# A change to a kernel

A Trainium2 kernel in Tile for eight cores. Each change is traced through the code before it is run; then its result is given, and at the end why.

## The inputs

From the reference program:

~~~python
kernel_name = 'mk_seq_postln_d1_jaxref_r8_49c300'
~~~

The reference program's inputs, by name, type and shape, before any split over the cores:

~~~text
L0_attn_x: bfloat16 [32, 256, 128]
L0_attn_wq: bfloat16 [128, 128]
L0_attn_wk: bfloat16 [128, 128]
L0_attn_wv: bfloat16 [128, 128]
L0_attn_wo: bfloat16 [128, 128]
L0_attn_bo: bfloat16 [128]
L0_ffn_w1_w: bfloat16 [512, 128]
L0_ffn_w1_s: bfloat16 [512]
L0_ffn_w2_w: bfloat16 [512, 128]
L0_ffn_w2_s: bfloat16 [512]
L0_ffn_h1_w: bfloat16 [512, 512]
L0_ffn_h1_s: bfloat16 [512]
L0_ffn_h2_w: bfloat16 [512, 512]
L0_ffn_h2_s: bfloat16 [512]
L0_ffn_w3_w: bfloat16 [128, 512]
L0_ffn_w3_s: bfloat16 [128]
~~~

## The kernel

This version passes the check below.

~~~python
import math
import numpy as np
import ml_dtypes
import concourse.bass as bass
import concourse.tile as tile
from concourse import mybir
from concourse.libnrt import ArmIdentity
from concourse.kernels.custom_comms.operand import get_peer_info
BF = mybir.dt.bfloat16
F32 = mybir.dt.float32
ALU = mybir.AluOpType
ACTF = mybir.ActivationFunctionType
ENG = mybir.EngineType
BRANCH = (ENG.PE, ENG.Activation, ENG.DVE, ENG.Pool, ENG.SP)
NB = 4
T = 256
H = 16
SHIFT = -10.0
DIAG = -14.0
EPS = 1e-5
REC_MIN, REC_MAX = 1e-33, 1e18
POOL_EMUL = (1, 3, 7)
POOL_EMUL_LAST = (1, 3, 5)
def input_shard_spec():
    return {"L0_attn_x": (("core_a", "core_b", "hbm"), None, None)}
def _bf(a):
    return np.asarray(a, np.float32).astype(ml_dtypes.bfloat16)
def _slopes():
    start = 2 ** (-2 ** (-(math.log2(H) - 3)))
    return np.array([start * start ** i for i in range(H)], np.float32).astype(np.float64)
def _split(v):
    hi = _bf(v).astype(np.float64)
    return hi, _bf(np.asarray(v, np.float64) - hi).astype(np.float64)
def _tables():
    s = _slopes()
    pos = np.arange(128)
    fq = np.zeros((128, 2, T))
    fk = np.zeros((128, T))
    for r in range(8):
        b = 16 * r + 8
        fk[b:b + 2, 128:] = pos
        fk[b + 2:b + 4, 128:] = 1
        fk[b + 4:b + 6, :128] = pos - 128
        fk[b + 6:b + 8, :128] = 1
        for g in range(2):
            sh = s[8 * g + r]
            hi, lo = _split(sh)
            fq[b, g, :128], fq[b + 1, g, :128] = -hi, -lo
            fq[b + 2, g, :128], fq[b + 3, g, :128] = _split(sh * (pos - 128) + SHIFT)
            fq[b + 4, g, 128:], fq[b + 5, g, 128:] = hi, lo
            fq[b + 6, g, 128:], fq[b + 7, g, 128:] = _split(-sh * pos + SHIFT)
            fq[b + 6, g, :128] = fq[b + 2, g, 128:] = DIAG
    dist = np.abs(pos[:, None] - pos[None, :])
    e = np.exp(SHIFT - DIAG - s[None, :, None] * dist[:, None, :])
    return _bf(np.concatenate([fk, fq.reshape(128, -1)], 1)), _bf(e.reshape(128, -1))
def kernel(tc, ins, outs):
    nc = tc.nc
    out = outs[0]
    feat_np, e_np = _tables()
    feat_d = nc.inline_tensor(feat_np, name="feat_c")
    e_d = nc.inline_tensor(e_np, name="e_c")
    x = ins["L0_attn_x"]
    with tc.sbuf_pool(name="const", bufs=1) as cp, \
         tc.sbuf_pool(name="work", bufs=1) as wp, \
         tc.psum_pool(name="ps", bufs=1) as pp:
        def mm():
            return pp.tile([128, 512], F32, name="mm", tag="mm", bufs=2)
        def mmb(tag="mm"):
            return pp.tile([128, 1024], BF, name="mmb" + tag, tag=tag, bufs=2)
        def big():
            return pp.tile([128, 2, 512], F32, name="s", tag="s", bufs=2)
        sched = {ENG.PE, ENG.Activation, ENG.DVE, ENG.Pool, ENG.SP}
        ident = cp.tile([128, 128], BF, name="ident")
        mask = cp.tile([128, 8], F32, name="mask")
        wqkvo = cp.tile([128, 4, 128], BF, name="wqkvo")
        xt = cp.tile([128, 8, 128], BF, name="xt")
        feat = cp.tile([128, 3 * T], BF, name="feat")
        ecst = cp.tile([128, H, 128], BF, name="ecst")
        w1T = cp.tile([128, 512], BF, name="w1T")
        w2T = cp.tile([128, 512], BF, name="w2T")
        h1T = cp.tile([128, 4, 512], BF, name="h1T")
        h2T = cp.tile([128, 4, 512], BF, name="h2T")
        h2F = cp.tile([128, 4, 512], BF, name="h2F")
        w3T = cp.tile([128, 4, 128], BF, name="w3T")
        w3n = cp.tile([128, 4, 128], BF, name="w3n")
        wqT = cp.tile([128, H, 16], BF, name="wqT")
        wkT = cp.tile([128, H, 16], BF, name="wkT")
        wvT = cp.tile([128, 128], BF, name="wvT")
        woT = cp.tile([128, 128], BF, name="woT")
        vaug = cp.tile([128, 8, H, 9], BF, name="vaug")
        zero2 = cp.tile([128, 2], F32, name="zero2")
        mhalf = cp.tile([128, 2], F32, name="mhalf")
        warm = cp.tile([128, 1], F32, name="warm")
        zeros = cp.tile([128, 512], BF, name="zeros")
        xb = cp.tile([128, 8, 128], F32, name="xb")
        xT = cp.tile([128, 1024], BF, name="xT")
        qs = cp.tile([128, NB, 2, T], BF, name="qs")
        ks = cp.tile([128, NB, 2, T], BF, name="ks")
        kblk = cp.tile([128, NB, 2, 8, T], BF, name="kblk")
        x1 = cp.tile([128, 8, 128], BF, name="x1")
        x1T = cp.tile([128, 1024], BF, name="x1T")
        y = [cp.tile([128, T], BF, name=f"y{b}") for b in range(NB)]
        every = [cp.tile([128, 8, T], BF, name=f"every{b}") for b in range(NB)]
        bo = cp.tile([128, 128], BF, name="bo")
        srow = {n: cp.tile([128, 512], BF, name=f"srow_{n}") for n in ("w1", "w2", "h2")}
        scol_raw = cp.tile([128, 2, 4], BF, name="scol_raw")
        scol = cp.tile([128, 2, 4], F32, name="scol")
        hA = [cp.tile([128, 4, T], BF, name=f"hA{b}") for b in range(NB)]
        hB = [cp.tile([128, 4, T], BF, name=f"hB{b}") for b in range(NB)]
        hC = [cp.tile([128, 4, T], BF, name=f"hC{b}") for b in range(NB)]
        s3 = cp.tile([128, 128], BF, name="s3")
        recs = cp.tile([128, NB, 2, H], F32, name="recs")
        okay = cp.tile([128, 128], BF, name="okay")
        ones = cp.tile([128, 1], BF, name="ones")
        count = cp.tile([1, 1], mybir.dt.int32, name="count")
        fq = feat[:, T:3 * T].rearrange("p (a c) -> p a c", a=2)
        fk = feat[:, 0:T]
        xr = x.rearrange("b (h p) d -> p (b h) d", p=128)
        er = e_d.rearrange("p (h c) -> p h c", h=H)
        def start():
            nc.sync.dma_start(out=xt[:, 0:2, :], in_=xr[:, 0:2, :])
            nc.scalar.dma_start(out=wqkvo[:, 1, :], in_=ins["L0_attn_wk"][:, :])
            nc.sync.dma_start(out=wqkvo[:, 0, :], in_=ins["L0_attn_wq"][:, :])
            nc.sync.dma_start(out=feat[:], in_=feat_d[:, :])
            nc.sync.dma_start(out=wqkvo[:, 2, :], in_=ins["L0_attn_wv"][:, :])
            nc.sync.dma_start(out=ecst[:, 0:8, :], in_=er[:, 0:8, :])
            nc.sync.dma_start(out=xt[:, 2:4, :], in_=xr[:, 2:4, :])
            nc.sync.dma_start(out=ecst[:, 8:16, :], in_=er[:, 8:16, :])
            nc.sync.dma_start(out=xt[:, 4:8, :], in_=xr[:, 4:8, :])
            nc.sync.dma_start(out=bo[:], in_=ins["L0_attn_bo"][None, :].broadcast_to([128, 128]))
            nc.sync.dma_start(out=wqkvo[:, 3, :], in_=ins["L0_attn_wo"][:, :])
            nc.vector.memset(zeros[:], 0.0)
            nc.vector.memset(warm[:], 0.0)
            nc.scalar.activation(out=warm[:], in_=warm[:], func=ACTF.Exp)
            nc.vector.memset(wkT[:], 0.0)
            nc.vector.memset(wqT[:], 0.0)
            nc.gpsimd.memset(ident[:], 0.0)
            nc.gpsimd.affine_select(out=ident[:], in_=ident[:], compare_op=ALU.not_equal, fill=1.0, base=0,
                                    pattern=[[-1, 128]], channel_multiplier=1)
            nc.gpsimd.memset(mask[:], 1.0)
            nc.gpsimd.affine_select(out=mask[:], in_=mask[:], compare_op=ALU.is_ge, fill=0.0, base=0,
                                    pattern=[[-16, 8]], channel_multiplier=1)
            nc.gpsimd.affine_select(out=mask[:], in_=mask[:], compare_op=ALU.is_ge, fill=0.0, base=15,
                                    pattern=[[16, 8]], channel_multiplier=-1)
            nc.vector.memset(kblk[:, 0, 1], 0.0)
            nc.gpsimd.memset(vaug[:, 0:2], 1.0)
            nc.gpsimd.memset(mhalf[:], -0.5)
            nc.gpsimd.memset(zero2[:], 0.0)
            nc.gpsimd.memset(ones[:], 1.0)
            nc.gpsimd.memset(kblk[:, 1].bitcast(F32), 0.0)
            nc.gpsimd.memset(vaug[:, 2:8], 1.0)
            nc.gpsimd.memset(kblk[:, 2].bitcast(F32), 0.0)
            nc.gpsimd.memset(kblk[:, 3].bitcast(F32), 0.0)
        scale_loads = [(t[:], ins[f"L0_ffn_{n}_s"][None, :].broadcast_to([128, 512])) for n, t in srow.items()]
        scale_loads += [(scol_raw[:, i, :], ins[f"L0_ffn_{n}_s"].rearrange("(m p) -> p m", p=128)) for i, n in enumerate(("h1", "h2"))]
        scale_loads += [(s3[:], ins["L0_ffn_w3_s"][None, :].broadcast_to([128, 128]))]
        scale_loads += [(w3n[:], ins["L0_ffn_w3_w"].rearrange("o (k c) -> o k c", k=4))]
        scale_loads = [scale_loads[i] for i in (0, 1, 3, 4, 2, 5, 6)]
        def scales(n, eng=None):
            for _ in range(n):
                o, i = scale_loads.pop(0)
                (nc.sync if eng is None else eng).dma_start(out=o, in_=i)
        def scale_prep():
            nc.gpsimd.tensor_copy(out=scol[:], in_=scol_raw[:])
        def xb_prep(b):
            nc.gpsimd.tensor_tensor(out=xb[:, 2 * b:2 * b + 2, :], in0=xt[:, 2 * b:2 * b + 2, :],
                                    in1=bo[:][:, None, :].broadcast_to([128, 2, 128]), op=ALU.add)
        def fold(t, s, out=None):
            nc.gpsimd.tensor_tensor(out=t if out is None else out, in0=t, in1=s, op=ALU.mult)
        wload = [(w1T[:], ins["L0_ffn_w1_w"][:, :]), (w2T[:], ins["L0_ffn_w2_w"][:, :])]
        wload += [(t[:, k, :], ins[f"L0_ffn_{n}_w"][:, k * 128:(k + 1) * 128]) for t, n in ((h1T, "h1"), (h2T, "h2")) for k in range(4)]
        wfold = [(w1T[:], srow["w1"][:]), (w2T[:], srow["w2"][:])]
        wfold += [(h2T[:, k, :], srow["h2"][:], h2F[:, k, :]) for k in range(4)]
        def weight_loads(n):
            for _ in range(min(n, len(wload))):
                o, i = wload.pop(0)
                nc.sync.dma_start(out=o, in_=i, transpose=True)
        def weight_folds(n):
            for _ in range(min(n, len(wfold))):
                fold(*wfold.pop(0))
        def load_xT(b0, b1, copy):
            p = mmb()
            n = 2 * (b1 - b0)
            for i in range(n):
                nc.tensor.transpose(p[:, i * 128:(i + 1) * 128], xt[:, 2 * b0 + i, :], ident[:])
            copy(xT[:, b0 * T:b1 * T], p[:, 0:n * 128])
        def proj(b, wT, g0, g1):
            p = mm()
            for g in range(g0, g1):
                nc.tensor.matmul(p[:, (g - g0) * T:(g - g0 + 1) * T], lhsT=wT[:, 8 * g:8 * g + 8, :].rearrange("p a c -> p (a c)"),
                                 rhs=xT[:, b * T:(b + 1) * T], start=True, stop=True)
            return p[:, 0:(g1 - g0) * T].rearrange("p (a c) -> p a c", a=g1 - g0)
        def q_proj(b, g0=0, g1=2):
            p = proj(b, wqT, g0, g1)
            nc.vector.tensor_tensor(out=qs[:, b, g0:g1, :], in0=p, in1=fq[:, g0:g1, :], op=ALU.add)
        def k_proj(b, g0=0, g1=2):
            p = proj(b, wkT, g0, g1)
            nc.vector.tensor_tensor(out=ks[:, b, g0:g1, :], in0=p, in1=fk[:, None, :].broadcast_to([128, g1 - g0, T]), op=ALU.add)
        def k_mask(eng, b, r, g0=0, g1=2):
            eng.tensor_scalar(out=kblk[:, b, g0:g1, r, :], in0=ks[:, b, g0:g1, :], scalar1=mask[:, r:r + 1], scalar2=None, op0=ALU.mult)
        def k_spread(b, g0=0, g1=2, r0=0):
            for r in range(r0, 8):
                nc.sync.dma_start(out=kblk[16 * r:16 * r + 16, b, g0:g1, r, :], in_=ks[16 * r:16 * r + 16, b, g0:g1, :])
        def v_proj(b):
            p = mm()
            for i in range(2):
                nc.tensor.matmul(p[:, i * 128:(i + 1) * 128], lhsT=xT[:, b * T + i * 128:b * T + (i + 1) * 128], rhs=wvT[:], start=True, stop=True)
            nc.vector.tensor_copy(out=vaug[:, 2 * b:2 * b + 2, :, 0:8], in_=p[:, 0:256].rearrange("p (t h d) -> p t h d", t=2, d=8))
        probs = {}
        avs = {}
        banks = {}
        def flip(b):
            return banks[b][:, 384:512].bitcast(BF)
        def scores(n):
            b, hp = divmod(n, 8)
            g, r0 = hp // 4, 2 * (hp % 4)
            s = big()
            for u in range(2):
                for jb in range(2):
                    nc.tensor.matmul(s[:, u, jb * T:(jb + 1) * T], lhsT=kblk[:, b, g, r0 + u, jb * 128:(jb + 1) * 128],
                                     rhs=qs[:, b, g, :], start=True, stop=True)
            p = wp.tile([128, 2, 4, 128], BF, name="p", tag="p", bufs=5)
            if n == 0:
                for u in range(2):
                    nc.scalar.activation(out=p[:, u].rearrange("p b c -> p (b c)"), in_=s[:, u, :], func=ACTF.Exp)
            else:
                nc.scalar.activation(out=p[:].rearrange("p a b c -> p (a b c)"), in_=s[:].rearrange("p a b -> p (a b)"), func=ACTF.Exp)
            probs[n] = p
        def emul(n):
            hp = n % 8
            d = probs[n][:, :, 0:4:3, :]
            if hp in (POOL_EMUL if n < 24 else POOL_EMUL_LAST):
                for u in range(2):
                    nc.gpsimd.tensor_tensor(out=d[:, u], in0=d[:, u], in1=ecst[:, 2 * hp + u, :][:, None, :].broadcast_to([128, 2, 128]), op=ALU.mult)
            else:
                nc.vector.tensor_tensor(out=d, in0=d, in1=ecst[:, 2 * hp:2 * hp + 2, :][:, :, None, :].broadcast_to([128, 2, 2, 128]), op=ALU.mult)
        def av(n):
            b, hp = divmod(n, 8)
            if hp == 0:
                banks[b] = pp.tile([128, 512], F32, name="av", tag="av", bufs=2)
                avs[b] = banks[b][:, 0:288].rearrange("p (i h d) -> p i h d", i=2, h=H)
            p = probs.pop(n)
            for u in range(2):
                h = 2 * hp + u
                for ib in range(2):
                    for jb in range(2):
                        nc.tensor.matmul(avs[b][:, ib, h, 0:9], lhsT=p[:, u, 2 * jb + ib, :], rhs=vaug[:, 2 * b + jb, h, :],
                                         start=(jb == 0), stop=(jb == 1))
        def layernorm_stats(r, n=2, neg=False):
            st = wp.tile([128, 2, 6], F32, name="st", tag="st", bufs=4)
            mv = wp.tile([128, 2, 2], F32, name="mv", tag="mv", bufs=4)
            ve = wp.tile([128, 2], F32, name="ve", tag="ve", bufs=4)
            rs = wp.tile([128, 2], F32, name="rs", tag="rs", bufs=4)
            for i in range(n):
                nc.vector.bn_stats(out=st[:, i, :], in_=r[:, i, :])
            for i in range(n):
                nc.vector.bn_aggr(out=mv[:, i, :], in_=st[:, i, :])
            nc.vector.tensor_scalar(out=ve[:, 0:n], in0=mv[:, 0:n, 1], scalar1=EPS, scalar2=None, op0=ALU.add)
            if neg:
                nm = wp.tile([128, 2], F32, name="nmean", tag="nmean", bufs=3)
                nc.gpsimd.tensor_tensor(out=nm[:], in0=zero2[:], in1=mv[:, :, 0], op=ALU.subtract)
            nc.gpsimd.tensor_tensor(out=rs[:, 0:n], in0=ve[:, 0:n], in1=mhalf[:, 0:n], op=ALU.pow)
            return (mv, rs, nm) if neg else (mv, rs)
        def layernorm_apply(r, mv, rs, dst):
            for i in range(len(dst)):
                nc.vector.tensor_scalar(out=dst[i], in0=r[:, i, :], scalar1=mv[:, i, 0:1], scalar2=rs[:, i:i + 1],
                                        op0=ALU.subtract, op1=ALU.mult)
        def layernorm_apply_act(r, mv, rs, negmean, dst, n=2):
            nm = wp.tile([128, 2], F32, name="nm", tag="nm", bufs=3)
            nc.gpsimd.tensor_tensor(out=nm[:], in0=negmean[:], in1=rs[:], op=ALU.mult)
            for i in range(n):
                nc.scalar.activation(out=dst[i], in_=r[:, i, :], func=ACTF.Identity, scale=rs[:, i:i + 1], bias=nm[:, i:i + 1])
        fin = {}
        def fin_norm(b):
            a = avs.pop(b)
            rec = recs[:, b]
            at = wp.tile([128, 2, H, 8], BF, name="at", tag="at", bufs=2)
            nc.vector.reciprocal(out=rec, in_=a[:, :, :, 8])
            nc.vector.tensor_tensor(out=at[:], in0=a[:, :, :, 0:8], in1=rec[:, :, :, None].broadcast_to([128, 2, H, 8]), op=ALU.mult)
            fin[b] = at
        def fin_transpose(b):
            at = fin.pop(b)
            pt = flip(b)
            for i in range(2):
                nc.tensor.transpose(pt[:, i * 128:(i + 1) * 128], at[:, i, :, :].rearrange("p h d -> p (h d)"), ident[:])
            atT = wp.tile([128, 256], BF, name="atT", tag="atT", bufs=2)
            nc.vector.tensor_copy(out=atT[:], in_=pt[:, 0:256])
            fin[b] = atT
        def fin_proj(b):
            atT = fin.pop(b)
            po = banks[b]
            for i in range(2):
                o = po[:, i * 128:(i + 1) * 128]
                nc.tensor.matmul(o, lhsT=atT[:, i * 128:(i + 1) * 128], rhs=woT[:], start=True, stop=True)
            fin[b] = po
        def fin_out(b):
            fin_proj(b)
            fin_stats(b)
        def fin_stats(b):
            po = fin.pop(b)
            r = wp.tile([128, 2, 128], F32, name="r", tag="r", bufs=2)
            nc.vector.tensor_tensor(out=r[:], in0=po[:, 0:256].rearrange("p (a c) -> p a c", a=2), in1=xb[:, 2 * b:2 * b + 2, :], op=ALU.add)
            fin[b] = (r, *layernorm_stats(r))
        def fin_apply(b):
            r, mv, rs = fin.pop(b)
            layernorm_apply(r, mv, rs, [x1[:, 2 * b + i, :] for i in range(2)])
        def fin_x1T(b, tag=None):
            p = mmb(tag) if tag else flip(b)
            for i in range(2):
                nc.tensor.transpose(p[:, i * 128:(i + 1) * 128], x1[:, 2 * b + i, :], ident[:])
            nc.vector.tensor_copy(out=x1T[:, b * T:(b + 1) * T].rearrange("p (i c) -> p i c", i=2), in_=p[:, 0:256].rearrange("p (c i) -> p i c", i=2))
        def glu_half(b, half, tag="mm"):
            xc = x1T[:, b * T:(b + 1) * T]
            t = wp.tile([128, 512], F32, name="gt", tag="gt", bufs=3)
            a = wp.tile([128, 512], F32, name="ga", tag="ga", bufs=2)
            u = []
            def mms(i, wT):
                if not u and tag == "s":
                    sb = big()
                    u.extend((sb[:, 0], sb[:, 1]))
                if len(u) == i:
                    u.append(pp.tile([128, 512], F32, name=f"u{tag}", tag=tag, bufs=2))
                for m in range(2):
                    mc = (2 * half + m) * 128
                    nc.tensor.matmul(u[i][:, m * T:(m + 1) * T], lhsT=wT[:, mc:mc + 128], rhs=xc, start=True, stop=True)
            def gate():
                mms(0, w1T)
                if tag == "s":
                    mms(1, w2T)
                nc.scalar.activation(out=t[:], in_=u[0][:, :], func=ACTF.Tanh, scale=0.5)
            def value():
                mms(1, w2T)
            def multiply():
                nc.vector.scalar_tensor_tensor(out=a[:], in0=t[:], scalar=1.0, in1=u[0][:, :], op0=ALU.add, op1=ALU.mult)
            def finish():
                nc.vector.scalar_tensor_tensor(out=hA[b][:, 2 * half:2 * half + 2, :].rearrange("p a c -> p (a c)"), in0=u[1][:, :], scalar=0.5,
                                               in1=a[:], op0=ALU.mult, op1=ALU.mult)
            return gate, value, lambda: (multiply(), finish()), multiply, finish
        def glu_now(b, half, tag="mm"):
            for f in glu_half(b, half, tag)[0:3]:
                f()
        def chunks(*banks):
            return [u[:, i * T:(i + 1) * T] for u in banks for i in range(2)]
        def big_chunks():
            u = big()
            return chunks(u[:, 0], u[:, 1])
        layers = {(0, False): (hA, hB, h1T, scol[:, 0, :]), (1, False): (hB, hC, h2T, scol[:, 1, :]), (1, True): (hB, hC, h2F, None)}
        def dense(b, layer, between={}):
            dense_act(b, layer, dense_mm(b, layer, big_chunks(), between))
        def dense_act(b, layer, u):
            _, dst, _, scale = layers[layer, False]
            for m in range(4):
                nc.scalar.activation(out=dst[b][:, m, :], in_=u[m], func=ACTF.Gelu, scale=scale[:, m:m + 1])
        def dense_mm(b, layer, u, between={}, ms=range(4), ks=range(4)):
            src, _, wT, _ = layers[layer, False]
            for m in ms:
                for k in ks:
                    nc.tensor.matmul(u[m], lhsT=wT[:, k, m * 128:(m + 1) * 128], rhs=src[b][:, k, :], start=(k == 0), stop=(k == 3))
                for f in between.get(m, ()):
                    f()
            return u
        def dense_pair(b, layer, c):
            src, dst, wT, scale = layers[layer, False]
            u = pp.tile([128, 512], F32, name="ud", tag="av", bufs=2)
            for i in range(2):
                m = 2 * c + i
                for k in range(4):
                    nc.tensor.matmul(u[:, i * T:(i + 1) * T], lhsT=wT[:, k, m * 128:(m + 1) * 128], rhs=src[b][:, k, :], start=(k == 0), stop=(k == 3))
                nc.scalar.activation(out=dst[b][:, m, :], in_=u[:, i * T:(i + 1) * T], func=ACTF.Gelu, scale=scale[:, m:m + 1])
        def dense_part(b, layer, c, tag, half=None):
            src, dst, wT, scale = layers[layer, True]
            u = big()[:, 0] if tag == "s" else pp.tile([128, 512], F32, name=f"u{tag}", tag=tag, bufs=2)
            ms = range(4) if half is None else range(2 * half, 2 * half + 2)
            for j, m in enumerate(ms):
                for k in range(4):
                    nc.tensor.matmul(u[:, j * 128:(j + 1) * 128], lhsT=wT[:, k, m * 128:(m + 1) * 128],
                                     rhs=src[b][:, k, c * 128:(c + 1) * 128], start=(k == 0), stop=(k == 3))
            nc.scalar.activation(out=dst[b][:, ms[0]:ms[-1] + 1, c * 128:(c + 1) * 128],
                                 in_=u[:, 0:128 * len(ms)].rearrange("p (m c) -> p m c", c=128), func=ACTF.Gelu)
        def last(b, part=(0, 1), tag="av"):
            h = hC[b]
            u = big()[:, 0] if tag == "s" else pp.tile([128, 512], F32, name="ul" + tag, tag=tag, bufs=2)
            n = len(part)
            for c, i in enumerate(part):
                o = u[:, c * 128:(c + 1) * 128]
                nc.tensor.matmul(o, lhsT=x1T[:, b * T + i * 128:b * T + (i + 1) * 128], rhs=ident[:], start=True, stop=False)
                for k in range(4):
                    nc.tensor.matmul(o, lhsT=h[:, k, i * 128:(i + 1) * 128], rhs=w3T[:, k, :], start=False, stop=(k == 3))
            r = u[:, 0:n * 128].rearrange("p (a c) -> p a c", a=n)
            dst = [y[b][:, i * 128:(i + 1) * 128] for i in part]
            if b == NB - 1:
                st = layernorm_stats(r, n)
                return lambda: layernorm_apply(r, *st, dst)
            st = layernorm_stats(r, n, True)
            return lambda: layernorm_apply_act(r, *st, dst)
        def range_test(b0, b1):
            f = recs[:, b0:b1].rearrange("p b i h -> p (b i h)")
            n = 32 * (b1 - b0)
            t = wp.tile([128, n], F32, name=f"tst{b0}")
            nc.vector.tensor_scalar(out=t[:], in0=f, scalar1=REC_MIN, scalar2=None, op0=ALU.is_ge)
            nc.vector.scalar_tensor_tensor(out=okay[:, 32 * b0:32 * b1], in0=f, scalar=REC_MAX, in1=t[:], op0=ALU.is_le, op1=ALU.mult)
        def range_count(tag):
            c = pp.tile([128, 512], F32, name="cnt", tag=tag, bufs=2)
            nc.tensor.matmul(c[0:1, 0:128], lhsT=ones[:], rhs=okay[:], start=True, stop=True)
            nc.vector.tensor_reduce(out=count[:], in_=c[0:1, 0:128], op=ALU.min, axis=mybir.AxisListType.X)
        def safe_attention():
            dist = wp.tile([128, 128], F32, name="dist")
            slope = wp.tile([128, H], F32, name="slope")
            nc.gpsimd.iota(dist[:], pattern=[[1, 128]], base=0, channel_multiplier=-1, allow_small_or_imprecise_dtypes=True)
            nc.vector.scalar_tensor_tensor(out=dist[:], in0=dist[:], scalar=-1.0, in1=dist[:], op0=ALU.mult, op1=ALU.max)
            for h, v in enumerate(_slopes()):
                nc.gpsimd.memset(slope[:, h:h + 1], -float(v))
            s = big()[:, 0]
            t = mmb("av")
            a = pp.tile([128, 2, H, 16], F32, name="av", tag="av", bufs=2)
            with tc.For_i(0, NB) as b:
                sel = bass.ds(b, 1)
                for g in range(2):
                    with tc.For_i(0, 8) as r:
                        bias = wp.tile([128, 128], F32, name="bias")
                        z = wp.tile([128, 4, 128], F32, name="z")
                        m = wp.tile([128, 2], F32, name="m")
                        p = wp.tile([128, 4, 128], BF, name="pn")
                        pT = wp.tile([128, 2, 2, 128], BF, name="pT")
                        for ib in range(2):
                            nc.tensor.matmul(s[:, ib * T:(ib + 1) * T], lhsT=qs[:, sel, g, ib * 128:(ib + 1) * 128].rearrange("p a c -> p (a c)"),
                                             rhs=kblk[:, sel, g, bass.ds(r, 1), :].rearrange("p a b c -> p (a b c)"), start=True, stop=True)
                        s4 = s.rearrange("p (a c) -> p a c", c=128)
                        z2 = z[:].rearrange("p (a c) d -> p a (c d)", a=2)
                        nc.vector.tensor_scalar(out=bias[:], in0=dist[:], scalar1=slope[:, bass.ds(8 * g + r, 1)], scalar2=SHIFT - DIAG,
                                                op0=ALU.mult, op1=ALU.add)
                        nc.vector.tensor_tensor(out=z[:, 0:4:3, :], in0=s4[:, 0:4:3, :], in1=bias[:][:, None, :].broadcast_to([128, 2, 128]), op=ALU.add)
                        nc.vector.tensor_copy(out=z[:, 1:3, :], in_=s4[:, 1:3, :])
                        nc.vector.tensor_reduce(out=m[:], in_=z2, op=ALU.max, axis=mybir.AxisListType.X)
                        nc.vector.tensor_tensor(out=z2, in0=z2, in1=m[:][:, :, None].broadcast_to([128, 2, T]), op=ALU.subtract)
                        nc.scalar.activation(out=p[:], in_=z[:], func=ACTF.Exp)
                        for ib in range(2):
                            for jb in range(2):
                                nc.tensor.transpose(t[:, (2 * jb + ib) * 128:(2 * jb + ib + 1) * 128], p[:, 2 * ib + jb, :], ident[:])
                        nc.vector.tensor_copy(out=pT[:].rearrange("p a b c -> p (a b c)"), in_=t[:, 0:512])
                        for ib in range(2):
                            for jb in range(2):
                                nc.tensor.matmul(a[:, ib, bass.ds(8 * g + r, 1), 0:9].rearrange("p a c -> p (a c)"), lhsT=pT[:, jb, ib, :],
                                                 rhs=vaug[:, bass.ds(2 * b + jb, 1), bass.ds(8 * g + r, 1), :].rearrange("p a b c -> p (a b c)"),
                                                 start=(jb == 0), stop=(jb == 1))
                rec = wp.tile([128, 2, H], F32, name="rec")
                at = wp.tile([128, 2, H, 8], BF, name="at", tag="at", bufs=2)
                nc.vector.reciprocal(out=rec[:], in_=a[:, :, :, 8])
                nc.vector.tensor_tensor(out=at[:], in0=a[:, :, :, 0:8], in1=rec[:][:, :, :, None].broadcast_to([128, 2, H, 8]), op=ALU.mult)
                for i in range(2):
                    nc.tensor.transpose(t[:, i * 128:(i + 1) * 128], at[:, i, :, :].rearrange("p h d -> p (h d)"), ident[:])
                atT = wp.tile([128, 256], BF, name="atT", tag="atT", bufs=2)
                nc.vector.tensor_copy(out=atT[:], in_=t[:, 0:256])
                for i in range(2):
                    nc.tensor.matmul(s[:, i * 128:(i + 1) * 128], lhsT=atT[:, i * 128:(i + 1) * 128], rhs=woT[:], start=True, stop=True)
                res = wp.tile([128, 2, 128], F32, name="r", tag="r", bufs=2)
                nc.vector.tensor_tensor(out=res[:], in0=s[:, 0:256].rearrange("p (a c) -> p a c", a=2), in1=xb[:, bass.ds(2 * b, 2), :], op=ALU.add)
                x1b = wp.tile([128, 2, 128], BF, name="x1b")
                layernorm_apply(res, *layernorm_stats(res), [x1b[:, i, :] for i in range(2)])
                nc.vector.tensor_copy(out=x1[:, bass.ds(2 * b, 2), :], in_=x1b[:])
                for i in range(2):
                    nc.tensor.transpose(t[:, i * 128:(i + 1) * 128], x1b[:, i, :], ident[:])
                nc.vector.tensor_copy(out=x1T[:, bass.ds(b * T, T)].rearrange("p (i c) -> p i c", i=2), in_=t[:, 0:256].rearrange("p (c i) -> p i c", i=2))
        arms = [ArmIdentity(k, n=256) for k in range(256)]
        home = {(a.node_id_4, a.logical): a for a in arms}
        outr = out.rearrange("(r b) (p i) d -> b p r (i d)", r=8, i=2)
        def route(arm, rank):
            base = arm.logical - arm.logical % 8
            src = home[(arm.node_id_4, base + rank)]
            return get_peer_info(src.pa, home[(arm.node_id_4, base)].pa)
        def send(cc, b):
            for arm in tc.SwitchCoreId([ENG.Pool, ENG.SP], n=256):
                rank = arm.logical % 8
                if rank:
                    to = route(arm, rank)
                    cc.remote_dma(every[b][:, rank, :], y[b][:], remote_sem=cc.sems[b], pid=to.peer_pid,
                                  routing_id=to.peer_routing_id, dma_engine_mask=to.peer_dma_mask)
                else:
                    nc.sync.dma_start(out=outr[b, :, 0, :], in_=y[b][:])
                    total = sum(route(arm, r).peer_dma_mask.bit_count() for r in range(1, 8))
                    cc.wait_inc(cc.sems[b], total, acquire=[every[b][:]])
                    nc.sync.dma_start(out=outr[b, :, 1:8, :], in_=every[b][:, 1:8, :])
        with tc.manual_schedule(engines=sched):
            start()
            def warmup(n):
                d = big()
                for _ in range(n):
                    nc.tensor.matmul(d[:, 0, :], lhsT=zeros[:, 0:128], rhs=zeros[:], start=True, stop=True)
            def pair(w):
                return w[:, 0:8, :].rearrange("p a c -> p (a c)"), w[:, 8:16, :].rearrange("p a c -> p (a c)")
            warmup(5)
            load_xT(0, 1, lambda o, i: nc.scalar.copy(out=o, in_=i))
            pw = mmb()
            nc.tensor.transpose(pw[:, 0:128], wqkvo[:, 1, :], ident[:])
            nc.tensor.transpose(pw[:, 128:256], wqkvo[:, 0, :], ident[:])
            nc.vector.tensor_copy(out=wkT[:, :, 0:8], in_=pw[:, 0:128].rearrange("p (h d) -> p h d", d=8))
            nc.vector.tensor_scalar(out=wqT[:, :, 0:8], in0=pw[:, 128:256].rearrange("p (h d) -> p h d", d=8),
                                    scalar1=1.0 / math.sqrt(8.0), scalar2=None, op0=ALU.mult)
            warmup(1)
            k_proj(0, 0, 1)
            pq = mm()
            nc.tensor.matmul(pq[:, 0:T], lhsT=pair(wqT)[0], rhs=xT[:, 0:T], start=True, stop=False)
            nc.tensor.matmul(pq[:, 0:T], lhsT=ident[:], rhs=fq[:, 0, :], start=False, stop=True)
            nc.scalar.copy(out=qs[:, 0, 0, :], in_=pq[:, 0:T])
            scales(2, nc.scalar)
            for r in range(2):
                k_mask(nc.vector, 0, r, 0, 1)
            warmup(1)
            k_proj(0, 1, 2)
            k_spread(0, 1, 2, 2)
            scores(0)
            for r in range(2, 6):
                k_mask(nc.vector, 0, r, 0, 1)
            pv = mmb()
            nc.tensor.transpose(pv[:, 0:128], wqkvo[:, 2, :], ident[:])
            nc.vector.tensor_copy(out=wvT[:], in_=pv[:, 0:128])
            scores(1)
            for r in range(6, 8):
                k_mask(nc.vector, 0, r, 0, 1)
            load_xT(1, 2, lambda o, i: nc.vector.tensor_copy(out=o, in_=i))
            v_proj(0)
            q_proj(0, 1, 2)
            for r in range(2):
                k_mask(nc.vector, 0, r, 1, 2)
            emul(0)
            slots = {n: [] for n in range(8 * NB)}
            def at(n, *fs):
                slots[n].extend(fs)
            late = {n: [] for n in range(8 * NB)}
            vcopy = lambda o, i: nc.vector.tensor_copy(out=o, in_=i)
            def wo_prep():
                po = mmb()
                nc.tensor.transpose(po[:, 0:128], wqkvo[:, 3, :], ident[:])
                nc.vector.tensor_copy(out=woT[:], in_=po[:, 0:128])
            def w3_prep():
                p3 = mmb()
                for k in range(4):
                    nc.tensor.transpose(p3[:, k * 128:(k + 1) * 128], w3n[:, k, :], ident[:])
                nc.vector.tensor_tensor(out=w3T[:], in0=p3[:, 0:512].rearrange("p (k c) -> p k c", k=4),
                                        in1=s3[:][:, None, :].broadcast_to([128, 4, 128]), op=ALU.mult)
            at(2, lambda: k_proj(1, 0, 1))
            at(3, lambda: k_proj(1, 1, 2), lambda: k_spread(1), lambda: weight_loads(3))
            at(4, lambda: q_proj(1, 0, 1))
            at(5, lambda: q_proj(1, 1, 2))
            at(6, lambda: v_proj(1))
            at(7, lambda: load_xT(2, 3, vcopy))
            for b, n, n2 in ((1, 8, 8), (2, 16, 13)):
                at(n2, lambda b=b: k_proj(b + 1, 0, 1))
                at(n2 + 1, lambda b=b: k_proj(b + 1, 1, 2), lambda b=b: k_spread(b + 1), lambda b=b: (scales(2), weight_loads(3)) if b == 1 else (weight_loads(99), scales(3)))
                at(n2 + 2, lambda b=b: q_proj(b + 1, 0, 1))
                at(n2 + 3, lambda b=b: q_proj(b + 1, 1, 2))
                at(n2 + 4, lambda b=b: v_proj(b + 1))
                at(n + 2, lambda b=b: fin_norm(b - 1))
                late[n + 4].append(lambda b=b: fin_transpose(b - 1))
                late[n + 5].append(lambda b=b: fin_out(b - 1))
                at(n + 8, lambda b=b: fin_apply(b - 1))
                late[n + 9].append(lambda b=b: fin_x1T(b - 1))
            at(10, wo_prep)
            at(11, lambda: load_xT(3, 4, vcopy))
            g00, g01, g10, g11 = glu_half(0, 0), glu_half(0, 1), glu_half(1, 0), glu_half(1, 1)
            early = {n: [] for n in range(8 * NB)}
            for n, g in ((19, g00), (21, g01), (28, g10), (30, g11)):
                at(n, g[0])
                at(n + 1, g[1])
                late[n + 1].append(g[2])
            d10, d10_tile = [], []
            u10 = wp.tile([128, 512], F32, name="u10")
            def d10_mm(ms, ks):
                if not d10:
                    d10_tile.append(mm())
                    d10.extend(chunks(d10_tile[0]) + [None, None])
                if ms[0] == 2 and d10[2] is None:
                    d10[2:] = chunks(big()[:, 0])
                dense_mm(0, 0, d10, ms=ms, ks=ks)
            def d10_copy():
                nc.vector.tensor_copy(out=u10[:], in_=d10_tile[0][:])
                d10[0:2] = chunks(u10)
            for n, m, ks_ in ((24, 0, (0, 1)), (25, 0, (2, 3)), (26, 1, (0, 1)), (27, 1, (2, 3))):
                at(n, lambda m=m, ks_=ks_: d10_mm((m,), ks_))
            late[27].append(d10_copy)
            at(26, lambda: fin_norm(2))
            late[28].append(lambda: fin_transpose(2))
            late[29].append(lambda: fin_out(2))
            late[31].append(lambda: fin_apply(2))
            late[5].append(lambda: xb_prep(0))
            late[12] += [lambda: xb_prep(1)]
            late[12] += [lambda: weight_folds(1)]
            late[14] += [lambda: weight_folds(1)]
            late[20] += [scale_prep]
            late[22] += [lambda: xb_prep(2)]
            late[30] += [lambda: xb_prep(3)]
            for n in range(2, 8 * NB):
                for f in early[n]:
                    f()
                scores(n)
                if n >= 3:
                    av(n - 3)
                for f in slots[n]:
                    f()
                emul(n - 1)
                for f in late[n]:
                    f()
            emul(31)
            d10_mm((2, 3), range(4))
            av(29)
            av(30)
            g20, g21, g30, g31 = glu_half(2, 0), glu_half(2, 1, "av"), glu_half(3, 0), glu_half(3, 1, "av")
            u1 = dense_mm(1, 0, big_chunks(), {1: [lambda: av(31), lambda: fin_norm(3), lambda: fin_x1T(2)]})
            dense_act(0, 0, d10)
            g20[0]()
            g20[1]()
            fin_transpose(3)
            dense_act(1, 0, u1)
            range_test(0, 4)
            fin_proj(3)
            range_count("av")
            fin_stats(3)
            u = big_chunks()
            dense_mm(0, 1, u)
            g20[3]()
            fin_apply(3)
            with tc.collective(replica_groups=[list(range(8))], shared_outs=[e[:] for e in every], sems=NB) as cc:
                cc.wait_entry_barrier(synchronizes=[])
                good = nc.values_load(count[0:1, 0:1], engines=BRANCH, skip_runtime_bounds_check_because="it is only compared with 128")
                with tc.If(good < 128, preferred_fallthrough_block=False):
                    safe_attention()
                    for b in range(2):
                        glu_now(b, 0, "av")
                        glu_now(b, 1, "av")
                    for m in range(2):
                        dense_pair(0, 0, m)
                    for m in range(2):
                        dense_pair(1, 0, m)
                    dense_mm(0, 1, u)
                    g20[0]()
                    g20[1]()
                    g20[3]()
                dense_act(0, 1, u)
                g20[4]()
                g21[0]()
                g21[1]()
                dense(1, 1, {0: [lambda: fin_x1T(3, "mm")], 1: [g21[2]], 3: [*g30[0:3], *g31[0:2], g31[3]]})
                weight_folds(99)
                dense(2, 0, {2: [w3_prep, g31[4]]})
                ln0 = last(0, (0, 1), "mm")
                ln0()
                ln1 = last(1)
                send(cc, 0)
                dense(3, 0)
                dense_part(2, 1, 0, "mm")
                dense_part(2, 1, 1, "mm")
                ln1()
                send(cc, 1)
                dense_part(3, 1, 0, "s", 0)
                ln2 = last(2)
                dense_part(3, 1, 0, "s", 1)
                dense_part(3, 1, 1, "mm", 0)
                dense_part(3, 1, 1, "mm", 1)
                ln2()
                send(cc, 2)
                ln3a = last(3, (0,), "s")
                ln3b = last(3, (1,), "av")
                ln3a()
                ln3b()
                send(cc, 3)
~~~

## The check

Each version is built for the chip and then run in the instruction-level simulator with its race detector on. The run must end, and the outputs must be finite and agree with the reference within bounds. A version can fail by a data race, a semaphore race, a deadlock, NaN or inf, wrong values, a read of memory that it has not written, or a refusal by the build. The simulator fills memory that was never written with NaN and refuses most reads of bytes that still belong to an earlier tile. Tile gives a tile its slot at its first write; tiles of one tag take their slots in the order in which the code first writes them, while other ready work may be reordered; a deadlock over slots is found when the kernel is built.

## Change 1, to the kernel above

~~~diff
--- before.py
+++ after.py
@@ -325,8 +325,6 @@
                     nc.tensor.matmul(u[i][:, m * T:(m + 1) * T], lhsT=wT[:, mc:mc + 128], rhs=xc, start=True, stop=True)
             def gate():
                 mms(0, w1T)
-                if tag == "s":
-                    mms(1, w2T)
                 nc.scalar.activation(out=t[:], in_=u[0][:, :], func=ACTF.Tanh, scale=0.5)
             def value():
                 mms(1, w2T)
@@ -552,17 +550,17 @@
                 at(n2 + 4, lambda b=b: v_proj(b + 1))
                 at(n + 2, lambda b=b: fin_norm(b - 1))
                 late[n + 4].append(lambda b=b: fin_transpose(b - 1))
-                late[n + 5].append(lambda b=b: fin_out(b - 1))
-                at(n + 8, lambda b=b: fin_apply(b - 1))
-                late[n + 9].append(lambda b=b: fin_x1T(b - 1))
+                late[n + (5 if b == 1 else 7)].append(lambda b=b: fin_out(b - 1))
+                at(n + (8 if b == 1 else 9), lambda b=b: fin_apply(b - 1))
+                late[n + (9 if b == 1 else 10)].append(lambda b=b: fin_x1T(b - 1))
             at(10, wo_prep)
             at(11, lambda: load_xT(3, 4, vcopy))
             g00, g01, g10, g11 = glu_half(0, 0), glu_half(0, 1), glu_half(1, 0), glu_half(1, 1)
             early = {n: [] for n in range(8 * NB)}
             for n, g in ((19, g00), (21, g01), (28, g10), (30, g11)):
-                at(n, g[0])
-                at(n + 1, g[1])
-                late[n + 1].append(g[2])
+                early[n].append(g[0])
+                at(n, g[1])
+                at(n + 1, g[2])
             d10, d10_tile = [], []
             u10 = wp.tile([128, 512], F32, name="u10")
             def d10_mm(ms, ks):
@@ -579,9 +577,7 @@
                 at(n, lambda m=m, ks_=ks_: d10_mm((m,), ks_))
             late[27].append(d10_copy)
             at(26, lambda: fin_norm(2))
-            late[28].append(lambda: fin_transpose(2))
-            late[29].append(lambda: fin_out(2))
-            late[31].append(lambda: fin_apply(2))
+            late[29].append(lambda: fin_transpose(2))
             late[5].append(lambda: xb_prep(0))
             late[12] += [lambda: xb_prep(1)]
             late[12] += [lambda: weight_folds(1)]
@@ -601,20 +597,22 @@
                 for f in late[n]:
                     f()
             emul(31)
+            fin_proj(2)
+            av(29)
             d10_mm((2, 3), range(4))
-            av(29)
             av(30)
+            fin_stats(2)
             g20, g21, g30, g31 = glu_half(2, 0), glu_half(2, 1, "av"), glu_half(3, 0), glu_half(3, 1, "av")
-            u1 = dense_mm(1, 0, big_chunks(), {1: [lambda: av(31), lambda: fin_norm(3), lambda: fin_x1T(2)]})
+            u1 = dense_mm(1, 0, big_chunks(), {0: [lambda: av(31), lambda: fin_norm(3), lambda: fin_apply(2)], 1: [lambda: fin_transpose(3)]})
+            fin_x1T(2)
             dense_act(0, 0, d10)
+            range_test(0, 4)
+            fin_proj(3)
+            fin_stats(3)
+            dense_act(1, 0, u1)
+            range_count("av")
             g20[0]()
             g20[1]()
-            fin_transpose(3)
-            dense_act(1, 0, u1)
-            range_test(0, 4)
-            fin_proj(3)
-            range_count("av")
-            fin_stats(3)
             u = big_chunks()
             dense_mm(0, 1, u)
             g20[3]()
~~~

### Trace

1. The hunks, in order.
 - `gate()`: drops `if tag == "s": mms(1, w2T)`. Touches GLU PSUM tiles of tag "s" only.
 - `fin_*` slots: for b=2 (`fin_*(1)`), `fin_out` moves from late 21 to late 23, `fin_apply` from slot 24 to 25, `fin_x1T` from late 25 to late 26. Tag "av" bank 1, tags "r", "st", "mv", "rs", buffers `x1`, `x1T`.
 - GLU: gates move to `early[19, 21, 28, 30]`, values to the same n, multiply/finish to slot n+1. Tags "mm", "gt", "ga".
 - `fin_transpose(2)` moves from late 28 to late 29; `fin_out(2)` and `fin_apply(2)` leave the loop.
 - Tail: `fin_proj(2)`, `fin_stats(2)`, `fin_apply(2)`, `fin_x1T(2)`, `fin_transpose(3)`, `range_test`, `range_count` and the g20 gate are reordered. Tags "av", "s", "mm".

2. Gate hunk. Is there a GLU with tag "s"? Calls are `glu_half(0, 0)`, `(0, 1)`, `(1, 0)`, `(1, 1)`, `(2, 0)`, `(3, 0)` with default "mm", and `"av"` for g21, g31 and `glu_now(b, ..., "av")`. None passes "s", so the removed lines never ran and no value matmul is lost.

3. "av" slots (2). `av(n - 3)` creates `banks[b]` when hp is 0: banks[0] at n=3, banks[1] at 11, banks[2] at 19, banks[3] at 27. Reuse at 19 needs the last use of banks[0]: `fin_x1T(0)`, late 17 (8+9), unchanged. Reuse at 27 needs `fin_x1T(1)`, which uses `flip(1)` and is now late 26 (16+10). Late 26 is emitted before `av(24)` at n=27, so the release precedes the first write of banks[3]. There is one iteration of margin, no more, but no cycle: the release is the DVE copy into `x1T`, which waits only for transposes already emitted.

4. Data order of b=1. `fin_norm(1)` in slot 18 follows `av(15)` in the same iteration; `fin_transpose(1)` is late 20; `fin_out(1)` late 23 pops `atT`; `fin_apply(1)` slot 25 pops the `(r, mv, rs)` tuple; `fin_x1T(1)` late 26 reads `x1`. `fin[1]` always holds the type the next call expects. `xb_prep(1)` at late 12 wrote the `xb` rows. g10's gate reads x1T columns 256:512 at early 28, after late 26. g00's gate at early 19 reads columns 0:256 written at late 17.

5. "mm" slots (2). The last projection user before the gates is `v_proj(3)` in slot 17 (n2=13, +4), evacuated there. By hand:
 - n=19: u0 in early, u1 in slot 19, both held. Slot 20 runs multiply and finish, releasing both.
 - n=21: g01 takes two; slot 22 releases both. Nothing in slots 19 to 22 takes an "mm" tile: `fin_transpose(1)` uses `flip`, `scale_prep` and `xb_prep` are SBUF.
 - n=24: `d10_mm` takes one; late 27 `d10_copy` releases it after m=1, k 2,3 in slot 27.
 - n=28: g10 takes two, released in slot 29; n=30: g11 takes two, released in slot 31.
 No third holder is first written while two are held. The late 27 copy precedes early 28. In this count the moves close cleanly.

6. Could the early gate block its own queue? At n=28 PE issues the gate matmuls, then `scores(28)`. The gate waits on a DVE copy of late 26 and, for its slot, at worst the late 27 copy; both depend only on PE work already issued. ACT gets Tanh before Exp of 28, and Tanh waits on those matmuls alone. No later instruction is needed, so no loop forms. "gt" has three buffers, and t of g00 is last read in slot 20, long before the fourth use at n=30.

7. GLU results. `hA[0]` half 0 is finished in slot 20 and half 1 in slot 22; `d10_mm` first reads `hA[0]` in slot 24. `hA[1]` is finished in slots 29 and 31; `dense_mm(1, 0, ...)` reads it after the loop. w1T and w2T folds are late 12 and 14, before early 19.

8. `fin_transpose(2)` at late 29: `fin_norm(2)` in slot 26 follows `av(23)` of n=26, so all of `avs[2]` exists. The flip region is columns 384:512 of the bank while avs uses 0:288, so `fin_norm` reads and flip writes do not overlap. Does a fresh start flag spoil a partial sum? The Trainium skill (PSUM) says `first_mm` clears bits, not data, over the bank; every accumulation in banks[2] closed by `av(23)`, so nothing open is hit. `fin_proj(2)` overwrites 0:256 after `fin_norm(2)` read them, a dependency Tile orders.

9. Tail, "fin" types: `fin_proj(2)` pops atT, stores the bank; `fin_stats(2)` pops it, stores the tuple; `fin_apply(2)` inside `between[0]` pops the tuple. For 3: `fin_norm(3)` after `av(31)`, `fin_transpose(3)` in `between[1]`, then `fin_proj(3)`, `fin_stats(3)`, and the untouched `fin_apply(3)`. `xb_prep(2)` (late 22) and `xb_prep(3)` (late 30) precede their readers. "r" has two slots: r(2) takes the one r(0) left, and r(3) the one r(1) left after slot 25.

10. Tail, PE/DVE cycle? PE: fin_proj(2), av(29), d10 m=2,3, av(30), dense m=0, av(31), dense m=1, transposes(3), dense m=2,3, x1T(2) transposes. DVE: stats(2), recip/mult(3), apply(2), atT(3) copy, x1T(2) copy. transposes(3) wait for the multiply, which waits for av(31), earlier on PE. x1T(2) transposes wait for apply(2), which waits for `fin_proj(2)`. Acyclic. av(31) needs `emul(31)`, emitted ahead.

11. "s" slots: scores(30), scores(31), then d10's tile A, u1's tile B, then `u = big_chunks()` C. A is read by `dense_act(0, 0, d10)`, emitted before C. B is read by `dense_act(1, 0, u1)`, also before C, hence before `safe_attention`'s `big()`. d10 chunks 0 and 1 are in SBUF u10, so the Gelu sources are all written. Accumulation groups of d10 and u1 run to completion for each m, and the inserted work uses other banks.

12. "av" at the tail: `range_count("av")` needs the slot of banks[2], last touched by `fin_x1T(2)`, now emitted ahead of it. `range_test` follows `fin_norm(3)`, so all 128 columns of recs are written. banks[3] is last read in `fin_stats(3)`, before the branch's `mmb("av")` or g21's tile. g20's gate at the end reads x1T columns of b=2, written by `fin_x1T(2)`; its two "mm" tiles follow g11's release. In the branch `g20[0]()` reuses u since `len(u)` is 2. g20's u1 is released by `g20[4]` before `fin_x1T(3, "mm")` writes.

13. Forecast. Every moved read has its writer emitted earlier and every slot reuse follows its release. The riskiest new placement is `fin_x1T(1)` at late 26, one iteration before banks[3] takes that bank; `late[n + (9 if b == 1 else 10)]` with `av(n - 3)` at n=27 closes it. No fault was found, so a pass is expected.

Verdict before the run: it passes the check (chance of passing: 93 in 100).

### Result

The version passed the check.

## Why change 1 passed

A near version deadlocked:

~~~text
concourse.bass_interp.DeadlockException: Deadlock detected!
Tile av_876 (needed by I-877, InstMatmult from kernel.py::247) is waiting for a slot of tag 'av' (without tag= or offset=, a tile's tag is its name) of pool 'ps' (bufs=2); all of that tag's slots are held by av_491, av_698.
If the tiles on a line above must be live at the same time, raise bufs= for their tag or give some of them another tag.
Core 0, ins I-878, InstMatmult from kernel.py::247 deadlocked waiting for instruction I-877, InstMatmult from kernel.py::247 to start in instruction I-878
[cut]
~~~

From that version to this one:

~~~diff
--- before.py
+++ after.py
@@ -552,6 +552,6 @@
                 late[n + 4].append(lambda b=b: fin_transpose(b - 1))
                 late[n + (5 if b == 1 else 7)].append(lambda b=b: fin_out(b - 1))
-                at(n + (8 if b == 1 else 10), lambda b=b: fin_apply(b - 1))
-                late[n + (9 if b == 1 else 11)].append(lambda b=b: fin_x1T(b - 1))
+                at(n + (8 if b == 1 else 9), lambda b=b: fin_apply(b - 1))
+                late[n + (9 if b == 1 else 10)].append(lambda b=b: fin_x1T(b - 1))
             at(10, wo_prep)
             at(11, lambda: load_xT(3, 4, vcopy))
~~~

The weak point is tag "av", two slots. `banks[b] = pp.tile([128, 512], F32, name="av", tag="av", bufs=2)` is first written by `av(n - 3)` with hp 0, so banks[3] takes its slot at n=27 and needs the one banks[1] holds. The last user of banks[1] is `fin_x1T(1)`, which transposes into `flip(b)` and copies out to `x1T`.

With `late[n + (9 if b == 1 else 10)]` and n=16, that call is emitted at late 26, one iteration before `av(24)`. The near version had 11: late 27. In iteration 27 the loop runs `av(n - 3)` before `late[n]`, so the first matmul into banks[3] precedes on the PE queue the transposes that would release banks[1]. The message says the new tile "is waiting for a slot of tag 'av'" with both slots held; banks[0] had its last use at late 17 and gave its slot to banks[2], so the holders are banks[1] and banks[2]. The second line, a matmul waiting for the preceding one to start, fits a queue stuck behind that tile. `fin_apply` moved from slot 26 to 25 with it, still ahead of the transposes. The rule comes from the message and the stated slot behaviour.

The trace in hindsight. The forecast was right. Step 3 decided it: late 26 precedes `av(24)` at n=27, with "one iteration of margin, no more"; the near version's deadlock confirms that margin. Step 3 is also right that the release "waits only for transposes already emitted": the transposes and copy at late 26 are emitted before iteration 27. Steps 5, 11 and 12 recount correctly: two "mm" holders at most, two "s" tiles, and `fin_x1T(2)` before `range_count("av")`. The result settles the doubts about the early gates and the tail order in the simulator; the chip was not run.

To carry over. When a change delays the last use of a tile in a two-slot tag, place that use and the first write of the tile two allocations later in emission order, including the order of calls inside one loop iteration.
